# A change to a kernel

A Trainium2 kernel in raw Bass. Each change is traced through the code before it is run; then its result is given, and at the end why.

## The inputs

The reference program's inputs, by name, type and shape:

~~~text
x: float32 [8, 512, 256]
ctx_1024: float32 [8, 1024, 256]
mask_1x1xSxS2_bk1: bool [1, 1, 512, 1024]
L0_xattn_w_q: float32 [256, 1024]
L0_xattn_w_k: float32 [256, 1024]
L0_xattn_w_v: float32 [256, 1024]
L0_xattn_w_o: float32 [1024, 256]
L0_ffn_kernel: float32 [256, 256]
L0_ffn_bias: float32 [256]
L0_ffn_a: float32 [256, 16]
L0_ffn_b: float32 [16, 256]
~~~

## The kernel

This version passes the check below. Parts that the changes do not touch are left out, as marked.

~~~python
import concourse.bass as bass
from concourse import mybir
from contextlib import ExitStack
fp32 = mybir.dt.float32
fp16 = mybir.dt.float16
i32 = mybir.dt.int32
u8 = mybir.dt.uint8
ALU = mybir.AluOpType
ACT = mybir.ActivationFunctionType
AX = mybir.AxisListType
P = 128
EPS = 1e-5
# ... lines 13 to 16 left out
WINDOW = 160
REST = WINDOW - P
GROUP = P // REST
WS = 64.0
def xattn_ffn(nc, x, ctx_in, mask, w_q, w_k, w_v, w_o, kern, bias, lora_a, lora_b, out):
    B, S, D = x.shape
    K = ctx_in.shape[1]
    HD = w_q.shape[1]
    DH = 64
    H = HD // DH
# ... lines 27 to 32 stand in the diff
    xt_v = x.rearrange("b (t p) d -> (b t) p d", p=P)
    out_v = out.rearrange("b (t p) d -> b t p d", p=P)
    outt_v = out.rearrange("b (t p) d -> (b t) p d", p=P)
    ctx_v = ctx_in.rearrange("b (t p) d -> b p t d", p=P)
    ctx_rows = ctx_in.rearrange("b k d -> (b k) d")
    mask_v = mask.rearrange("a c (t p) k -> p (a c t) k", p=P)
    es = ExitStack()
    with es:
        def sb(name, shape, dt=fp32):
            return es.enter_context(nc.sbuf_tensor(name, shape, dt))
        def sem(name):
            return es.enter_context(nc.semaphore(name))
        ident = sb("ident", [P, P])
        ones_row = sb("ones_row", [1, P])
        ones_h = sb("ones_h", [P, P], fp16)
        neg_half = sb("neg_half", [P, ST])
        ffn_w = sb("ffn_w", [P, DT, D])
# ... lines 50 to 64 left out
        class Layout:
            def __init__(self):
                self.at = 0
            def take(self, shape, dt=fp32):
                n = 1
                for s in shape:
                    n *= s
                words = n if dt in (fp32, i32) else n // 2
                a = arena[:, self.at:self.at + words]
                self.at += words
                assert self.at * 4 <= ARENA, self.at * 4
                if dt != fp32:
                    a = a.bitcast(dt)
                names = [f"a{i}" for i in range(len(shape))]
                if len(shape) == 1:
                    return a
                return a.rearrange(f"p ({' '.join(names)}) -> p {' '.join(names)}",
                                   **{m: s for m, s in zip(names[1:], shape[1:])})
# ... lines 83 to 115 left out
        f_raw = Layout()
        raw_w = [f_raw.take([DT * HD]) for _ in range(4)]
        w_hi = [f.take([DT * HD], fp16) for _ in range(4)]
# ... lines 119 to 126 stand in the diff
        xT_lo = f.take([DT, S], fp16)
        cT_hi = f.take([DT, 2, WINDOW], fp16)
# ... lines 129 to 133 left out
        v_hi = [f.take([H, DH + 1], fp16) for _ in range(2)]
        v_lo = [f.take([H, DH + 1], fp16) for _ in range(2)]
        vr_hi = [f.take([NG, GROUP, DH + 1], fp16) for _ in range(2)]
        vr_lo = [f.take([NG, GROUP, DH + 1], fp16) for _ in range(2)]
# ... lines 138 to 141 left out
        penalty = an.take([K], fp16)
        key_no = an.take([K], fp16)
# ... lines 144 to 153 stand in the diff
        oT_lo = f.take([HT, P], fp16)
        x1 = f.take([D])
        x1b = f.take([D])
        x2 = f.take([D])
# ... lines 158 to 160 left out
        x_res, y = spare[:, 0:2], spare[:, 2:4]
        ln_stats = f.take([ST, 6])
# ... lines 163 to 172 stand in the diff
        gp_s = ps_a
# ... lines 174 to 181 stand in the diff
        ident_made = sem("ident_made")
        consts_made = sem("consts_made")
# ... lines 184 to 196 left out
        ffn_made = sem("ffn_made")
# ... lines 198 to 225 left out
        split_hi = sem("split_hi")
        split_lo = [sem(f"split_lo{i}") for i in range(4)]
        scaled = sem("scaled")
        ffn_split = sem("ffn_split")
        ffn_steps = sem("ffn_steps")
# ... lines 231 to 239 stand in the diff
        item_hi = sem("item_hi")
        item_done = sem("item_done")
        k_moved = sem("k_moved")
        q_moved = [sem(f"q_moved{i}") for i in range(NG)]
# ... lines 244 to 256 stand in the diff
        out_made = sem("out_made")
        out_stored = [sem(f"out_stored{i}") for i in range(2)]
# ... lines 259 to 277 left out
        def item_evacuation(eng, kind, i, j, src, copy, scale_copy):
# ... lines 279 to 286 left out
            n = 512 // DH
            return copy(g_v[:, i, j * n:(j + 1) * n, 0:DH], src[:, :].rearrange("p (h d) -> p h d", h=n))
# ... lines 289 to 348 stand in the diff
            def bank(self, i):
                return i % LANES
        W_ORDER = (1, 2, 0, 3)
        def split_low(eng, i):
            eng.wait_ge(scaled, W_ORDER.index(i) + 1)
            eng.tensor_tensor(w_lo[i], raw_w[i], w_hi[i], ALU.subtract).then_inc(split_lo[i], 1)
# ... lines 355 to 358 left out
        def ffn_weights(dve):
            steps = [0]
            def link(ins):
                steps[0] += 1
                ins.then_inc(ffn_steps, 1)
                dve.wait_ge(ffn_steps, steps[0])
            dve.wait_ge(ffn_max_all, 1)
            link(nc.vector.tensor_scalar(ffn_scale[:, 2:3], ffn_scale[:, 1:2], 1.0 / QMAX, None, ALU.mult))
            link(nc.vector.reciprocal(ffn_scale[:, 3:4], ffn_scale[:, 2:3]))
            link(nc.vector.tensor_scalar(ffn_t[:, :, :], ffn_w[:, :, :], ffn_scale[:, 3:4], ROUND, ALU.mult, ALU.add))
            link(nc.vector.tensor_scalar(ffn_w[:, :, :], ffn_t[:, :, :], ROUND, QMAX, ALU.subtract, ALU.min))
            link(nc.vector.tensor_scalar(ffn_t[:, :, :], ffn_w[:, :, :], -8.0, ffn_scale[:, 2:3], ALU.max, ALU.mult))
            dve.wait_ge(lora_made, 1)
            link(nc.vector.tensor_tensor(ffn_w[:, :, :], ffn_t[:, :, :],
                                         p_lora[:, :].rearrange("p (t n) -> p t n", t=DT), ALU.add))
            dve.wait_ge(bias_made, 1)
            link(nc.vector.tensor_copy(bias_all[:, :], p_bias[:, 0:D]))
            dve.sem_inc(ffn_made, 1)
        def fast_sp(sp):
            def move_keys(s, done):
                sp.wait_ge(item_done, done)
                dst = f_k[1 - s.par].rearrange("p (m e) i k -> p m e (i k)", e=2)
                src = k_pair.rearrange("p m i k -> p m (i k)")
                for half in range(2):
                    for e in range(2):
                        sp.dma_start(dst[half * DH:(half + 1) * DH, :, e, :],
                                     src[e * DH:(e + 1) * DH, :, :]).then_inc(k_moved, 16)
            def move_queries(s, done, grp):
                sp.wait_ge(item_done, done)
                dst = f_q[1 - s.par].rearrange("p (m e) q -> p m e q", e=2)
                m = slice(GROUP // 2 * grp, GROUP // 2 * (grp + 1))
                for e in range(2):
                    own, other = slice(e * DH, (e + 1) * DH), slice((1 - e) * DH, (2 - e) * DH)
                    sp.dma_start(dst[own, m, e, :], q_pair_hi[own, m, :]).then_inc(q_moved[grp], 16)
                    sp.dma_start(dst[other, m, e, :], q_pair_lo[own, m, :]).then_inc(q_moved[grp], 16)
            s = Start()
# ... lines 395 to 446 stand in the diff
                kind, j = name[0], int(name[1:] or 0)
                act.wait_ge(item_made, s.item(i, 1))
# ... lines 449 to 453 left out
                elif kind == "x":
                    ins = nc.scalar.activation(xT_hi[:, j, :], bank[:, :], ACT.Copy)
# ... lines 456 to 462 stand in the diff
                elif kind == "v":
                    n = H // 2
                    ins = nc.scalar.activation(v_hi[par][:, n * j:n * (j + 1), 0:DH],
                                               bank[:, :].rearrange("p (h d) -> p h d", h=n), ACT.Copy,
                                               scale=span[:, KEEP:KEEP + 1])
                elif kind == "r":
                    src = bank[:, :].rearrange("p (g e d) -> p g e d", e=GROUP, d=DH)
                    for e in range(GROUP):
                        ins = nc.scalar.activation(vr_hi[par][:, 2 * j:2 * j + 2, e, 0:DH], src[:, :, e, :],
# ... lines 472 to 487 stand in the diff
                if name == "n":
                    ins = nc.scalar.activation(x2T_hi.rearrange("p t q -> p (t q)"), bank[:, 0:D], ACT.Copy)
                else:
                    m = slice(HT // 2 * int(name[1]), HT // 2 * (int(name[1]) + 1))
                    ins = nc.scalar.activation(oT_hi[:, m, :].rearrange("p t q -> p (t q)"), bank[:, :], ACT.Copy)
                ins.then_inc(item_hi, 1)
# ... lines 494 to 542 stand in the diff
                dve.wait_ge(item_hi, s.hi_item(i, 1))
                bank = p_item[s.bank(i)]
# ... lines 545 to 563 left out
                elif kind == "r":
                    src = bank[:, :].rearrange("p (g e d) -> p g e d", e=GROUP, d=DH)
                    for e in range(GROUP):
                        ins = nc.vector.scalar_tensor_tensor(
                            out=vr_lo[par][:, 2 * j:2 * j + 2, e, 0:DH], in0=src[:, :, e, :],
                            scalar=span[:, REST_KEEP + e:REST_KEEP + e + 1],
                            in1=vr_hi[par][:, 2 * j:2 * j + 2, e, 0:DH], op0=ALU.mult, op1=ALU.subtract)
# ... lines 571 to 597 stand in the diff
                        nc.vector.memset(vr_lo[par][:, :, :, DH], 0.0)
                        nc.vector.tensor_scalar(v_hi[par][:, :, DH], ones_h[:, 0:H], span[:, KEEP:KEEP + 1], None, ALU.mult)
                        for e in range(GROUP):
# ... lines 601 to 608 stand in the diff
                    split_before = sum(other in SPLIT for other, _ in s.late[:i - len(s.proj)])
                    dve.wait_ge(item_hi, s.hi_item(len(s.proj) + split_before, 1))
                else:
                    dve.wait_ge(item_made, s.item(i, 1))
                if name[0] == "o":
                    m = slice(HT // 2 * int(name[1]), HT // 2 * (int(name[1]) + 1))
                    nc.vector.tensor_tensor(oT_lo[:, m, :].rearrange("p t q -> p (t q)"), bank[:, :],
                                            oT_hi[:, m, :].rearrange("p t q -> p (t q)"), ALU.subtract) \
                        .then_inc(item_done, 1)
                elif name == "n":
# ... lines 619 to 681 stand in the diff
            def halves(dst, terms, first=True, last=True):
                n = 3 * len(terms)
                for j, (a_hi, a_lo, b_hi, b_lo) in enumerate(terms):
                    for i, (a, c) in enumerate(((a_hi, b_hi), (a_hi, b_lo), (a_lo, b_hi))):
                        at = 3 * j + i
                        mm = nc.tensor.matmul(dst, a, c, start=(first and at == 0), stop=(last and at == n - 1))
                return mm
            def claim(s, i):
                if s.k >= 0 or i >= LANES:
                    pe.wait_ge(item_done, s.item(i, 1 - LANES))
                return p_item[s.bank(i)]
            def item(s, i, name):
# ... lines 694 to 709 stand in the diff
                    a, z = K_TILES * j, K_TILES * (j + 1)
                    for m in range(a, z):
                        cols = slice(m * P, (m + 1) * P)
# ... lines 713 to 715 left out
                elif kind == "q":
                    cols = slice(j * P, (j + 1) * P)
                    mm = halves(bank[:, :], [(wt(0, 0)[:, d, cols], wt(0, 1)[:, d, cols], xT_hi[:, d, :],
                                              xT_lo[:, d, :]) for d in range(DT)])
                else:
                    part = 0 if kind == "v" else 1
                    cols = slice(j * 512, (j + 1) * 512)
# ... lines 723 to 813 stand in the diff
            eng.wait_ge(scaled, 4)
            eng.wait_ge(split_lo[0], 1)
            eng.wait_ge(split_lo[2], 1)
            eng.wait_ge(ffn_made, 1)
            eng.wait_ge(xn_made, ST)
        def general_sp(sp):
            after_setup(sp)
            for w, src in ((wq, w_q), (wk, w_k), (wv, w_v), (wo, w_o)):
                sp.dma_start(w, src.rearrange("(t p) n -> p t n", p=P)).then_inc(w_loaded, 16)
            with sp.Fori(0, B) as b:
                sp.wait_ge(y_made, b * ST + 1)
                sp.dma_start(g_x[:, :, :], x_v[b]).then_inc(gx_loaded, 16)
                sp.dma_start(g_c[:, :, :], ctx_v[b]).then_inc(gc_loaded, 16)
                for t in range(ST):
                    sp.wait_ge(y_made, b * ST + (t + 2))
                    sp.dma_start(out_v[b, t], g_y[:, t % 2, :]).then_inc(y_stored[t % 2], 16)
            for i in range(2):
                sp.wait_ge(y_stored[i], 16 * (B * ST // 2 + 1))
        def general_pool(pool):
            after_setup(pool)
            nc.gpsimd.memset(g_v[:, :, :, DH:DH + 1], 1.0).then_inc(g_ones, 1)
            with pool.Fori(0, B) as b:
                pool.wait_ge(g_var, b * (ST + 1) + 1)
                nc.gpsimd.tensor_tensor(rstd[:, :], var_eps[:, :], neg_half[:, :], ALU.pow).then_inc(g_rstd, 1)
                for t in range(ST):
                    pool.wait_ge(g_var, b * (ST + 1) + (t + 2))
                    nc.gpsimd.tensor_tensor(rstd[:, 0:1], var_eps[:, 0:1], neg_half[:, 0:1],
                                            ALU.pow).then_inc(g_rstd, 1)
# ... lines 842 to 878 left out
                def link(ins, apart=False):
                    chain[0] += 1
                    ins.then_inc(g_dve, 1)
                    dve.wait_ge(g_dve, base + chain[0])
                    if apart:
                        nc.vector.memset(wait_slot[:, :], 0.0)
# ... lines 885 to 954 left out
        def general_pe(pe):
# ... lines 956 to 965 left out
            with pe.Fori(0, B) as b:
                for n, (kind, i, j) in enumerate(ITEMS):
                    dst = gp_t[n % 2]
# ... lines 969 to 997 left out
                def scores(u):
                    t, h = u // H, u % H
                    lo = DH * (h % 2)
                    for c in range(K // 512):
                        mm = nc.tensor.matmul(gp_s[:, u % 2, c * 512:(c + 1) * 512],
                                              g_qT[lo:lo + DH, h // 2, t * P:(t + 1) * P],
                                              g_kT[lo:lo + DH, h // 2, c * 512:(c + 1) * 512], start=True, stop=True)
                    mm.then_inc(g_scores, 1)
# ... lines 1006 to 1059 left out
        def _(sp):
# ... lines 1061 to 1067 left out
        def _(pool):
# ... lines 1069 to 1091 left out
        def _(act):
# ... lines 1093 to 1106 left out
        def _(dve):
            steps = [0]
            def link(ins):
                steps[0] += 1
                ins.then_inc(setup_dve, 1)
                dve.wait_ge(setup_dve, steps[0])
# ... lines 1113 to 1175 left out
        def _(pe):
# ... lines 1177 to 1199 left out
def kernel(**inputs):
# ... lines 1201 to 1206 left out
    for name in _INS:
        a = _np.ascontiguousarray(inputs[name])
        arrays[f"in_{name}_dram"] = a
        args.append(nc.dram_tensor(f"in_{name}_dram", a.shape, _mybir.dt.from_np(a.dtype), kind="ExternalInput").ap())
    for i, (shape, dtype) in enumerate(_OUTS):
        dt = _mybir.dt.from_np(_np.dtype(dtype))
        args.append(nc.dram_tensor(f"out_{i}_dram", shape, dt, kind="ExternalOutput").ap())
# ... lines 1214 to 1217 left out
~~~

## The check

Each version is built for the chip and then run in the instruction-level simulator with its race detector on. The run must end, and the outputs must be finite and agree with the reference within bounds. A version can fail by a data race, a semaphore race, a deadlock, NaN or inf, wrong values, a read of memory that it has not written, or a refusal by the build. The simulator fills memory that was never written with NaN and refuses most reads of bytes that still belong to an earlier tile.

## Change 1, to the kernel above

~~~diff
--- before.py
+++ after.py
@@ -27,6 +27,7 @@
     R = lora_a.shape[1]
     ST, KT, DT, HT = S // P, K // P, D // P, HD // P
     NG = H // GROUP
+    PV_BEHIND, HALF_BUFS, TURN_BUFS = 3, 3, 4
     SCALE = DH ** -0.5
     F_EXP = SCALE / (WS * WS)
     x_v = x.rearrange("b (t p) d -> b p t d", p=P)
@@ -119,8 +120,7 @@
         w_lo = [f.take([DT * HD], fp16) for _ in range(4)]
         f_ffn_hi = f.take([DT, D], fp16)
         f_ffn_lo = f.take([DT, D], fp16)
-        c_all = f.take([B, 2, D])
-        c_in = f.take([2, D])
+        c_in = [f.take([2, D]) for _ in range(2)]
         x_in = f.take([ST, D])
         xn = f.take([ST, D])
         xT_hi = f.take([DT, S], fp16)
@@ -144,10 +144,10 @@
         key_left = an.take([K], fp16)
         counts = an.take([K], fp16)
         scratch = an.take([K], fp16)
-        probs = [f.take([WINDOW, GROUP]) for _ in range(2)]
-        pT_hi = [f.take([GROUP + 1, P], fp16) for _ in range(2)]
-        pT_lo = [f.take([GROUP + 1, P], fp16) for _ in range(2)]
-        neg_max = f.take([2, GROUP])
+        probs = [f.take([GROUP, WINDOW]) for _ in range(2)]
+        p_half = [f.take([2, GROUP + 1, P], fp16) for _ in range(HALF_BUFS)]
+        pT = [f.take([2, GROUP + 1, P], fp16) for _ in range(TURN_BUFS)]
+        neg_max = [f.take([GROUP]) for _ in range(2)]
         inv_sum = [f.take([GROUP]) for _ in range(2)]
         attn = [f.take([HD]) for _ in range(2)]
         oT_hi = f.take([HT, P], fp16)
@@ -163,10 +163,14 @@
         ln_mv = f.take([ST, 2])
         ln_var = f.take([ST])
         ln_rstd = f.take([ST])
+        ln_minus = f.take([ST])
+        ln_shift = f.take([ST])
         t_stats = f.take([6])
         t_mv = f.take([2])
         t_var = f.take([1])
+        t_minus = f.take([1])
         t_rstd = f.take([1])
+        t_shift = f.take([1])
         MIXED, FIRST, END, START, T0, T1, T2, SLOT, HEAD = 0, 1, 2, 3, 4, 5, 6, 8, 10
         KEEP, REST_KEEP = 11, 12
         ps_a = es.enter_context(nc.psum_tensor("ps_a", [P, 2, 1024], fp32))
@@ -174,8 +178,8 @@
         ps_b = [es.enter_context(nc.psum_tensor(f"ps_b{i}", [P, 512], fp32)) for i in range(4)]
         gp_t = ps_b[0:2]
         gp_o, gp_w = ps_b[2], ps_b[3]
-        p_scores = ps_a[:, 0, :].rearrange("p (i n) -> p i n", i=2)
-        p_trans = ps_a[:, 1, :]
+        p_scores = [ps_a[:, i, :].rearrange("p (i n) -> p i n", i=2) for i in range(2)]
+        p_max = [p_scores[i][:, 0, 2 * WINDOW:2 * WINDOW + GROUP] for i in range(2)]
         p_out = ps_b[0]
         p_lora, p_bias = ps_b[0], ps_a[:, 1, 512:1024]
         p_item = ps_b[1:4]
@@ -231,9 +235,9 @@
         keep_made = sem("keep_made")
         x_loaded = sem("x_loaded")
         gathered = [sem(f"gathered{i}") for i in range(2)]
-        c_loaded = sem("c_loaded")
         f_chain = sem("f_chain")
         ln_var_made = sem("ln_var_made")
+        ln_pow_made = sem("ln_pow_made")
         ln_rstd_made = sem("ln_rstd_made")
         xn_made = sem("xn_made")
         item_made = sem("item_made")
@@ -244,13 +248,14 @@
         scored = sem("scored")
         max_made = sem("max_made")
         exp_made = sem("exp_made")
-        turned = sem("turned")
-        pT_hi_made = sem("pT_hi_made")
-        pT_lo_made = sem("pT_lo_made")
+        p_hi_made = sem("p_hi_made")
+        p_lo_made = sem("p_lo_made")
+        turned = [sem(f"turned{i}") for i in range(TURN_BUFS)]
         pv_made = sem("pv_made")
         attn_made = sem("attn_made")
         res_loaded = [sem(f"res_loaded{i}") for i in range(2)]
         t_var_made = sem("t_var_made")
+        t_pow_made = sem("t_pow_made")
         t_rstd_made = sem("t_rstd_made")
         x1b_made = sem("x1b_made")
         x2_made = sem("x2_made")
@@ -289,60 +294,43 @@
         NS = ST * NG
         NT = B * ST
         LAST = B * NS
-        SLOTS = LAST + 2 * NG
+        SLOTS = LAST + 3 * NG
         LANES = 3
-        PROJ = [["c", "x0"], ["x1"], ["k0", "k1"], ["k2"],
-                ["k3", "v0"], ["v1"], ["r0", "r1"], [],
-                ["q0"], ["q1"], ["q2", "q3"], [],
-                ["q4", "q5"], ["q6"], ["q7"], []]
-        LATE = [[("o0", 1)], [("n", 2), ("o1", 1)], [("f", 2)], [("w", 1)]]
+        PROJ = [["c", "x0"], ["x1"], ["k0", "k1"], ["k2", "k3"],
+                ["q0", "q1"], [], ["q2"], ["q3"],
+                ["q4", "q5"], [], ["q6"], ["q7"],
+                ["v0", "v1"], [], ["r0"], ["r1"]]
+        LATE = [[("n", 3)], [("f", 3), ("w", 2)], [("o0", 1)], [("o1", 1)]]
         K_TILES = 2
         ALL_PROJ = [i for slot in PROJ for i in slot]
-        AHEAD = "q5"
         SPLIT = ("o0", "o1", "n")
-        LOOP_AT, LOOP_END = 2 * NG, 2 * NG + 2 * NS * ((B - 2) // 2)
         def slot_items(k):
             proj = PROJ[k % NS] if k < LAST - NS else []
             late = [(name, k // NG - back) for name, back in LATE[k % NG] if 0 <= k // NG - back < NT]
             return proj, late
-        def items_before(k):
-            n = hi = len(ALL_PROJ)
-            for j in range(k):
-                proj, late = slot_items(j)
-                n, hi = n + len(proj) + len(late), hi + len(proj) + sum(name in SPLIT for name, _ in late)
-            return n, hi
-        PAIR_ITEMS, PAIR_HI = [items_before(LOOP_AT + 2 * NS)[i] - items_before(LOOP_AT)[i] for i in range(2)]
-        assert all(sum(map(len, slot_items(k))) <= LANES for k in range(SLOTS))
-        assert PAIR_ITEMS % LANES == 0
+        items_at, hi_at = [len(ALL_PROJ)], [len(ALL_PROJ)]
+        for k in range(SLOTS):
+            proj, late = slot_items(k)
+            assert len(proj) + len(late) <= LANES
+            items_at.append(items_at[k] + len(proj) + len(late))
+            hi_at.append(hi_at[k] + len(proj) + sum(name in SPLIT for name, _ in late))
         class Slot:
-            def __init__(self, k, turn=None):
-                self.k, self.turn = k, turn
+            def __init__(self, k):
+                self.k = k
                 self.u, self.batch, self.par = k % NS, k // NS, k // NS % 2
                 self.t, self.g = self.u // NG, self.u % NG
                 self.proj, self.late = slot_items(k)
                 self.norm_ahead = k < LAST - 2 * NS
             def before(self):
-                return Slot(self.k - 1, self.turn)
+                return Slot(self.k - 1)
             def bank(self, i):
-                return (items_before(self.k)[0] + i) % LANES
-            def per_pair(self, n, first):
-                return first if self.turn is None else self.turn * n + first
-            def slots(self, each, more=0):
-                return self.per_pair(2 * NS * each, self.k * each + more)
-            def batches(self, each, more):
-                return self.per_pair(2 * each, self.batch * each + more)
-            def tiles(self, tile, each, more):
-                return self.per_pair(2 * ST * each, tile * each + more)
+                return (items_at[self.k] + i) % LANES
             def item(self, i, more=0):
-                return self.per_pair(PAIR_ITEMS, items_before(self.k)[0] + i + more)
+                return items_at[self.k] + i + more
             def hi_item(self, i, more=0):
-                return self.per_pair(PAIR_HI, items_before(self.k)[1] + i + more)
-        def all_slots(eng, run):
-            for k in range(SLOTS):
-                run(Slot(k))
-        class Start(Slot):
-            def __init__(self):
-                self.k, self.turn, self.batch, self.par, self.proj = -1, None, -1, 1, ALL_PROJ
+                return hi_at[self.k] + i + more
+        class Start:
+            k, batch, par, proj = -1, -1, 1, ALL_PROJ
             def item(self, i, more=0):
                 return i + more
             hi_item = item
@@ -395,52 +383,91 @@
             sp.wait_ge(xn_made, ST)
             sp.dma_start(x_in, x_v[1]).then_inc(x_loaded, 16)
             move_keys(s, ALL_PROJ.index("k3") + 1)
-            sp.wait_ge(gathered[1], 16 * 2 * (B - 1))
-            sp.dma_start(c_in, c_all[:, 1]).then_inc(c_loaded, 16)
             for grp in range(NG):
                 move_queries(s, ALL_PROJ.index(f"q{GROUP // 2 * (grp + 1) - 1}") + 1, grp)
+            def turn_probs(k):
+                sp.wait_ge(p_lo_made, k + 1)
+                if k >= TURN_BUFS:
+                    sp.wait_ge(pv_made, k - TURN_BUFS + 1)
+                sp.dma_start_transpose(
+                    pT[k % TURN_BUFS].rearrange("p i h q -> p (i h) q"),
+                    p_half[k % HALF_BUFS].rearrange("p i h q -> p (i h q)")).then_inc(turned[k % TURN_BUFS], 16)
             def slot(s):
-                if "k3" in s.proj:
-                    move_keys(s, s.item(len(s.proj)))
+                if s.k < LAST:
+                    turn_probs(s.k)
+                if s.k >= 1:
+                    b = s.before()
+                    if "k3" in b.proj:
+                        move_keys(b, b.item(len(b.proj)))
+                    for grp in range(NG):
+                        if f"q{GROUP // 2 * (grp + 1) - 1}" in b.proj:
+                            move_queries(b, b.item(len(b.proj)), grp)
                 if s.u == 8 and s.norm_ahead:
-                    sp.wait_ge(xn_made, s.batches(ST, 2 * ST))
-                    sp.dma_start(x_in, x_v[s.per_pair(2, s.batch + 2)]).then_inc(x_loaded, 16)
-                    sp.dma_start(c_in, c_all[:, s.per_pair(2, s.batch + 2)]).then_inc(c_loaded, 16)
-                for grp in range(NG):
-                    if f"q{GROUP // 2 * (grp + 1) - 1}" in s.proj:
-                        move_queries(s, s.item(len(s.proj)), grp)
-                tile = s.k // NG
-                if s.g == 2 and s.k < LAST:
+                    sp.wait_ge(xn_made, ST * (s.batch + 2))
+                    sp.dma_start(x_in, x_v[s.batch + 2]).then_inc(x_loaded, 16)
+                tile = s.k // NG - 1
+                if s.g == 2 and 0 <= tile < NT:
                     if tile >= 2:
-                        sp.wait_ge(t_var_made, s.tiles(tile, 1, -1))
-                    sp.dma_start(x_res[:, tile % 2], xt_v[s.tiles(tile, 1, 0)]).then_inc(res_loaded[tile % 2], 16)
-                if s.g == 3 and tile >= 2:
-                    sp.wait_ge(out_made, s.tiles(tile, 1, -1))
-                    sp.dma_start(outt_v[s.tiles(tile, 1, -2)], y[:, tile % 2]).then_inc(out_stored[tile % 2], 16)
-            all_slots(sp, slot)
+                        sp.wait_ge(t_var_made, tile - 1)
+                    sp.dma_start(x_res[:, tile % 2], xt_v[tile]).then_inc(res_loaded[tile % 2], 16)
+                tile = s.k // NG - 3
+                if s.g == 3 and 0 <= tile:
+                    sp.wait_ge(out_made, tile + 1)
+                    sp.dma_start(outt_v[tile], y[:, tile % 2]).then_inc(out_stored[tile % 2], 16)
+            for k in range(SLOTS):
+                slot(Slot(k))
             for i in range(2):
-                sp.wait_ge(out_stored[i], 16 * (B * ST // 2 + 1))
+                sp.wait_ge(out_stored[i], 16 * (NT // 2 + 1))
         def fast_pool(pool):
-            for b in range(B):
+            def gather(b):
                 for j in range(2):
                     nc.gpsimd.indirect_dma_start(
-                        out=c_in[:, j, :] if b == 0 else c_all[:, b, j, :], out_offset=None, in_=ctx_rows,
+                        out=c_in[b % 2][:, j, :], out_offset=None, in_=ctx_rows,
                         in_offset=bass.IndirectOffsetOnAxis(ap=key_rows[:, b, j:j + 1], axis=0)) \
-                        .then_inc(gathered[min(b, 1)], 16)
+                        .then_inc(gathered[b % 2], 16)
             def norm(n):
                 pool.wait_ge(ln_var_made, n)
-                nc.gpsimd.tensor_tensor(ln_rstd, ln_var, neg_half[:, :], ALU.pow).then_inc(ln_rstd_made, 1)
+                nc.gpsimd.tensor_tensor(ln_rstd, ln_var, neg_half[:, :], ALU.pow).then_inc(ln_pow_made, 1)
+                pool.wait_ge(ln_pow_made, n - 1)
+                nc.gpsimd.tensor_tensor(ln_shift, ln_minus, ln_rstd, ALU.mult).then_inc(ln_rstd_made, 1)
+            def split_probs(k):
+                pool.wait_ge(exp_made, k + 1)
+                if k >= HALF_BUFS:
+                    old = k - HALF_BUFS
+                    pool.wait_ge(turned[old % TURN_BUFS], 16 * (old // TURN_BUFS + 1))
+                pr = probs[k % 2]
+                main, rest = pr[:, :, 0:P], pr[:, :, P:WINDOW].rearrange("p e k -> p k e")
+                def half(i):
+                    h = p_half[k % HALF_BUFS]
+                    return h[:, i, 0:GROUP, :], h[:, i, GROUP, :].rearrange("p (k e) -> p k e", e=GROUP)
+                (hi_main, hi_rest), (lo_main, lo_rest) = half(0), half(1)
+                nc.gpsimd.tensor_copy(hi_main, main).then_inc(p_hi_made, 1)
+                nc.gpsimd.tensor_copy(hi_rest, rest).then_inc(p_hi_made, 1)
+                pool.wait_ge(p_hi_made, 2 * k + 1)
+                nc.gpsimd.tensor_tensor(lo_main, main, hi_main, ALU.subtract)
+                pool.wait_ge(p_hi_made, 2 * k + 2)
+                nc.gpsimd.tensor_tensor(lo_rest, rest, hi_rest, ALU.subtract).then_inc(p_lo_made, 1)
+            gather(0)
+            gather(1)
             split_low(nc.gpsimd, 3)
             norm(2)
             def slot(s):
-                if s.g == 0 and s.k >= 2 * NG:
-                    tile = s.k // NG - 2
-                    pool.wait_ge(t_var_made, s.tiles(tile, 1, 1))
-                    nc.gpsimd.tensor_tensor(t_rstd, t_var, neg_half[:, 0:1], ALU.pow).then_inc(t_rstd_made, 1)
+                if s.k < LAST:
+                    split_probs(s.k)
+                tile = s.k // NG - 2
+                if s.g == 2 and 0 <= tile < NT:
+                    pool.wait_ge(t_var_made, tile + 1)
+                    nc.gpsimd.tensor_tensor(t_rstd, t_var, neg_half[:, 0:1], ALU.pow).then_inc(t_pow_made, 1)
+                    pool.wait_ge(t_pow_made, tile + 1)
+                    nc.gpsimd.tensor_tensor(t_shift, t_minus, t_rstd, ALU.mult).then_inc(t_rstd_made, 1)
                     nc.gpsimd.tensor_tensor(x1b, x1, bias_all[:, :], ALU.add).then_inc(x1b_made, 1)
+                if s.u == 1 and s.norm_ahead:
+                    pool.wait_ge(item_made, 1 if s.batch == 0 else items_at[s.k - 1 - NS] + 1)
+                    gather(s.batch + 2)
                 if s.u == 11 and s.norm_ahead:
-                    norm(s.batches(1, 3))
-            all_slots(pool, slot)
+                    norm(s.batch + 3)
+            for k in range(SLOTS):
+                slot(Slot(k))
         def fast_act(act):
             def item(s, i, name):
                 par = 1 - s.par
@@ -456,7 +483,7 @@
                 elif kind == "k":
                     a, z = K_TILES * j, K_TILES * (j + 1)
                     if j == 0 and s.k >= 0:
-                        act.wait_ge(k_moved, s.batches(64, 64))
+                        act.wait_ge(k_moved, 64 * (s.batch + 1))
                     ins = nc.scalar.activation(
                         k_pair[:, a:z, 0, :],
                         bank[:, 0:(z - a) * WINDOW].rearrange("p (m k) -> p m k", m=z - a), ACT.Copy)
@@ -472,16 +499,22 @@
                                                    ACT.Copy, scale=span[:, REST_KEEP + e:REST_KEEP + e + 1])
                 else:
                     if j % 2 == 0 and s.k >= 0:
-                        act.wait_ge(q_moved[j // 2], s.batches(64, 64))
+                        act.wait_ge(q_moved[j // 2], 64 * (s.batch + 1))
                     ins = nc.scalar.activation(q_pair_hi[:, j, :], bank[:, :], ACT.Copy)
                 ins.then_inc(item_hi, 1)
-            def exps(s):
-                act.wait_ge(max_made, s.slots(1, 2))
+            def exps(k):
+                act.wait_ge(max_made, k + 1)
+                if k >= 2:
+                    act.wait_ge(p_lo_made, k - 1)
                 for h in range(GROUP):
-                    ins = nc.scalar.activation(probs[(s.k + 1) % 2][:, :, h],
-                                               p_scores[:, h // 2, h % 2 * WINDOW:(h % 2 + 1) * WINDOW], ACT.Exp,
-                                               bias=neg_max[:, 1, h:h + 1], scale=F_EXP)
+                    ins = nc.scalar.activation(probs[k % 2][:, h, :],
+                                               p_scores[k % 2][:, h // 2, h % 2 * WINDOW:(h % 2 + 1) * WINDOW],
+                                               ACT.Exp, bias=neg_max[k % 2][:, h:h + 1], scale=F_EXP)
                 ins.then_inc(exp_made, 1)
+            def norm_apply(t, n):
+                act.wait_ge(ln_rstd_made, n)
+                nc.scalar.activation(xn[:, t, :], x_in[:, t, :], ACT.Identity, bias=ln_shift[:, t:t + 1],
+                                     scale=ln_rstd[:, t:t + 1]).then_inc(xn_made, 1)
             def tail_item(s, i, name):
                 act.wait_ge(item_made, s.item(i, 1))
                 bank = p_item[s.bank(i)]
@@ -494,49 +527,52 @@
             s = Start()
             for i, name in enumerate(ALL_PROJ):
                 item(s, i, name)
-                if name == "k3":
+                if name == "q1":
+                    for t in range(ST):
+                        norm_apply(t, 2)
+                if name == "q5":
+                    exps(0)
+                if name == "v1":
                     act.wait_ge(ffn_made, 1)
                     nc.scalar.activation(f_ffn_hi, ffn_w[:, :, :], ACT.Copy).then_inc(split_hi, 1)
-                if name == AHEAD:
-                    exps(s)
             def slot(s):
-                if s.k < LAST:
-                    act.wait_ge(turned, s.slots(1, 1))
-                    nc.scalar.activation(pT_hi[s.k % 2].rearrange("p h q -> p (h q)"),
-                                         p_trans[:, 0:(GROUP + 1) * P], ACT.Copy).then_inc(pT_hi_made, 1)
+                for name, tile in s.late:
+                    if name == "n":
+                        act.wait_ge(t_rstd_made, tile + 1)
+                        nc.scalar.activation(x2, x1, ACT.Identity, bias=t_shift[:, :], scale=t_rstd[:, :]) \
+                            .then_inc(x2_made, 1)
                 if s.k < LAST - 1:
-                    exps(s)
+                    exps(s.k + 1)
                 for i, name in enumerate(s.proj):
                     item(s, i, name)
                 for i, (name, _) in enumerate(s.late):
                     if name in SPLIT:
                         tail_item(s, len(s.proj) + i, name)
-            all_slots(act, slot)
+                if s.norm_ahead and s.u >= NS - ST:
+                    norm_apply(s.u - (NS - ST), s.batch + 3)
+            for k in range(SLOTS):
+                slot(Slot(k))
         def fast_dve(dve):
             links = [0]
-            def link(s, ins):
+            def link(ins):
                 links[0] += 1
                 ins.then_inc(f_chain, 1)
-                dve.wait_ge(f_chain, s.per_pair(PAIR_LINKS, links[0]))
-            PAIR_LINKS = 2 * (NS * 2 + 2 * ST + 2)
+                dve.wait_ge(f_chain, links[0])
             start = Start()
             dve.sem_inc(out_stored[0], 16)
             dve.sem_inc(out_stored[1], 16)
-            def norm_stats(s, t, n):
+            def norm_stats(t, n):
                 dve.wait_ge(x_loaded, n)
                 ins = nc.vector.bn_stats(ln_stats[:, t, :], x_in[:, t, :])
                 if t == ST - 1:
-                    link(s, ins)
-            def norm_var(s):
+                    link(ins)
+            def norm_var():
                 nc.vector.memset(wait_slot[:, :], 0.0)
                 for t in range(ST):
                     ins = nc.vector.bn_aggr(ln_mv[:, t, :], ln_stats[:, t, :])
-                link(s, ins)
+                link(ins)
+                nc.vector.tensor_scalar(ln_minus, ln_mv[:, :, 0], -1.0, None, ALU.mult)
                 nc.vector.tensor_scalar(ln_var, ln_mv[:, :, 1], EPS, None, ALU.add).then_inc(ln_var_made, 1)
-            def norm_apply(t, n):
-                dve.wait_ge(ln_rstd_made, n)
-                nc.vector.tensor_scalar(xn[:, t, :], x_in[:, t, :], ln_mv[:, t, 0:1], ln_rstd[:, t:t + 1],
-                                        ALU.subtract, ALU.mult).then_inc(xn_made, 1)
             def item(s, i, name):
                 par = 1 - s.par
                 kind, j = name[0], int(name[1:] or 0)
@@ -571,27 +607,20 @@
                 else:
                     ins = nc.vector.tensor_tensor(q_pair_lo[:, j, :], bank[:, :], q_pair_hi[:, j, :], ALU.subtract)
                 ins.then_inc(item_done, 1)
-            def maxima(s):
-                dve.wait_ge(scored, s.slots(1, 2))
-                link(s, nc.vector.tensor_reduce(
-                    neg_max[:, 0, :].rearrange("p (i e) -> p i e", i=2),
-                    p_scores[:, :, 0:2 * WINDOW].rearrange("p i (e k) -> p i e k", e=2), AX.X, ALU.max, negate=True))
-                nc.vector.tensor_scalar(neg_max[:, 1, :], neg_max[:, 0, :], F_EXP, None, ALU.mult) \
-                    .then_inc(max_made, 1)
+            def maxima(k):
+                dve.wait_ge(scored, k + 1)
+                link(nc.vector.tensor_reduce(
+                    p_max[k % 2].rearrange("p (i e) -> p i e", i=2),
+                    p_scores[k % 2][:, :, 0:2 * WINDOW].rearrange("p i (e k) -> p i e k", e=2), AX.X, ALU.max,
+                    negate=True))
+                nc.vector.tensor_scalar(neg_max[k % 2], p_max[k % 2], F_EXP, None, ALU.mult).then_inc(max_made, 1)
             split_low(nc.vector, 1)
             for i, name in enumerate(ALL_PROJ):
                 item(start, i, name)
                 if name == "k3":
-                    ffn_weights(dve)
-                    dve.wait_ge(split_hi, 5)
-                    nc.vector.tensor_tensor(f_ffn_lo, ffn_w[:, :, :], f_ffn_hi, ALU.subtract).then_inc(ffn_split, 1)
-                if name == "v1":
                     for t in range(ST):
-                        norm_stats(start, t, 32)
-                    norm_var(start)
-                if name == "q1":
-                    for t in range(ST):
-                        norm_apply(t, 2)
+                        norm_stats(t, 32)
+                    norm_var()
                 if name == "q2":
                     for par in range(2):
                         nc.vector.memset(v_lo[par][:, :, DH], 0.0)
@@ -601,8 +630,12 @@
                             ins = nc.vector.tensor_scalar(vr_hi[par][:, :, e, DH], ones_h[:, 0:NG],
                                                           span[:, REST_KEEP + e:REST_KEEP + e + 1], None, ALU.mult)
                     ins.then_inc(keep_made, 1)
-                if name == AHEAD:
-                    maxima(start)
+                if name == "q5":
+                    maxima(0)
+                if name == "q7":
+                    ffn_weights(dve)
+            dve.wait_ge(split_hi, 5)
+            nc.vector.tensor_tensor(f_ffn_lo, ffn_w[:, :, :], f_ffn_hi, ALU.subtract).then_inc(ffn_split, 1)
             def tail_item(s, i, name, tile):
                 bank = p_item[s.bank(i)]
                 if name in SPLIT:
@@ -619,63 +652,52 @@
                     nc.vector.tensor_tensor(x2T_lo.rearrange("p t q -> p (t q)"), bank[:, 0:D],
                                             x2T_hi.rearrange("p t q -> p (t q)"), ALU.subtract).then_inc(item_done, 1)
                 elif name == "w":
-                    dve.wait_ge(res_loaded[tile % 2], s.per_pair(16 * ST, 16 * (tile // 2 + 1)))
+                    dve.wait_ge(res_loaded[tile % 2], 16 * (tile // 2 + 1))
                     nc.vector.scalar_tensor_tensor(out=x1, in0=bank[:, 0:D], scalar=1.0 / (WS * WS),
                                                    in1=x_res[:, tile % 2], op0=ALU.mult, op1=ALU.add) \
                         .then_inc(item_done, 1)
                     dve.wait_ge(item_done, s.item(i, 1))
-                    link(s, nc.vector.bn_stats(t_stats, x1))
+                    link(nc.vector.bn_stats(t_stats, x1))
                     nc.vector.memset(wait_slot[:, :], 0.0)
-                    link(s, nc.vector.bn_aggr(t_mv, t_stats))
+                    link(nc.vector.bn_aggr(t_mv, t_stats))
+                    nc.vector.tensor_scalar(t_minus, t_mv[:, 0:1], -1.0, None, ALU.mult)
                     nc.vector.tensor_scalar(t_var, t_mv[:, 1:2], EPS, None, ALU.add).then_inc(t_var_made, 1)
                 else:
-                    dve.wait_ge(x1b_made, s.tiles(tile, 1, 1))
-                    dve.wait_ge(out_stored[tile % 2], s.per_pair(16 * ST, 16 * (tile // 2 + 1)))
+                    dve.wait_ge(x1b_made, tile + 1)
+                    dve.wait_ge(out_stored[tile % 2], 16 * (tile // 2 + 1))
                     nc.vector.tensor_tensor(y[:, tile % 2], bank[:, 0:D], x1b, ALU.add).then_inc(out_made, 1)
-                    dve.wait_ge(out_made, s.tiles(tile, 1, 1))
+                    dve.wait_ge(out_made, tile + 1)
                     dve.sem_inc(item_done, 1)
             def slot(s):
-                for name, tile in s.late:
-                    if name == "n":
-                        dve.wait_ge(t_rstd_made, s.tiles(tile, 1, 1))
-                        nc.vector.tensor_scalar(x2, x1, t_mv[:, 0:1], t_rstd, ALU.subtract, ALU.mult) \
-                            .then_inc(x2_made, 1)
-                if 2 <= s.k <= LAST + 1:
-                    k = s.k - 2
+                k = s.k - PV_BEHIND - 1
+                if 0 <= k < LAST:
                     out_bank = p_out[:, 0:GROUP * (DH + 1)].rearrange("p (h d) -> p h d", h=GROUP)
-                    dve.wait_ge(pv_made, s.slots(1, -1))
-                    link(s, nc.vector.reciprocal(inv_sum[k % 2], out_bank[:, :, DH]))
+                    dve.wait_ge(pv_made, k + 1)
+                    link(nc.vector.reciprocal(inv_sum[k % 2], out_bank[:, :, DH]))
                     nc.vector.tensor_tensor(
                         attn[k // NG % 2][:, k % NG * GROUP * DH:(k % NG + 1) * GROUP * DH]
                         .rearrange("p (h d) -> p h d", h=GROUP),
                         out_bank[:, :, 0:DH], inv_sum[k % 2].unsqueeze(2).broadcast_to([P, GROUP, DH]), ALU.mult) \
                         .then_inc(attn_made, 1)
-                b = s.before()
+                b = s.before() if s.k >= 1 else None
                 first = 1
-                if s.k >= 1:
+                if b:
                     for i, name in enumerate(b.proj[:first]):
                         item(b, i, name)
                 if s.k < LAST - 1:
-                    maxima(s)
-                if s.k >= 1:
+                    maxima(s.k + 1)
+                if b:
                     for i, name in enumerate(b.proj[first:]):
                         item(b, first + i, name)
                     for i, (name, tile) in enumerate(b.late):
                         tail_item(b, len(b.proj) + i, name, tile)
-                if s.k < LAST:
-                    dve.wait_ge(pT_hi_made, s.slots(1, 1))
-                    nc.vector.tensor_tensor(pT_lo[s.k % 2].rearrange("p h q -> p (h q)"),
-                                            p_trans[:, 0:(GROUP + 1) * P],
-                                            pT_hi[s.k % 2].rearrange("p h q -> p (h q)"), ALU.subtract) \
-                        .then_inc(pT_lo_made, 1)
                 if s.norm_ahead and s.u in (9, 10):
                     for t in range(ST // 2 * (s.u - 9), ST // 2 * (s.u - 8)):
-                        norm_stats(s, t, s.batches(16, 16 * 3))
+                        norm_stats(t, 16 * (s.batch + 3))
                 if s.norm_ahead and s.u == 11:
-                    norm_var(s)
-                if s.norm_ahead and s.u >= NS - ST:
-                    norm_apply(s.u - (NS - ST), s.batches(1, 3))
-            all_slots(dve, slot)
+                    norm_var()
+            for k in range(SLOTS):
+                slot(Slot(k))
         def fast_pe(pe):
             def wt(i, half):
                 return (w_hi, w_lo)[half][i].rearrange("p (t n) -> p t n", t=HT if i == 3 else DT)
@@ -694,16 +716,14 @@
                 kind, j = name[0], int(name[1:] or 0)
                 bank = claim(s, i)
                 if kind == "c":
-                    if s.k < 0:
-                        pe.wait_ge(gathered[0], 16 * 2)
-                    else:
-                        pe.wait_ge(c_loaded, s.batches(16, 16))
+                    b = s.batch + 1
+                    pe.wait_ge(gathered[b % 2], 32 * (b // 2 + 1))
                     for d in range(DT):
                         for part in range(2):
                             mm = nc.tensor.transpose(bank[:, (2 * d + part) * P:(2 * d + part + 1) * P],
-                                                     c_in[:, part, d * P:(d + 1) * P], ident[:, :])
+                                                     c_in[b % 2][:, part, d * P:(d + 1) * P], ident[:, :])
                 elif kind == "x":
-                    pe.wait_ge(xn_made, s.batches(ST, 2 * ST))
+                    pe.wait_ge(xn_made, ST * (s.batch + 2))
                     for t in range(ST):
                         mm = nc.tensor.transpose(bank[:, t * P:(t + 1) * P], xn[:, t, j * P:(j + 1) * P], ident[:, :])
                 elif kind == "k":
@@ -723,91 +743,81 @@
                     mm = halves(bank[:, :], [(cT_hi[:, d, part, 0:P], cT_lo[:, d, part, 0:P], wt(2, 0)[:, d, cols],
                                               wt(2, 1)[:, d, cols]) for d in range(DT)])
                 mm.then_inc(item_made, 1)
-            def scores(s):
-                k = s.k + 1
+            def scores(k):
                 par, t, grp = k // NS % 2, k % NS // NG, k % NG
                 if t == 0:
-                    pe.wait_ge(q_moved[grp], s.per_pair(128, 64 * (k // NS + 1)))
+                    pe.wait_ge(q_moved[grp], 64 * (k // NS + 1))
                     if grp == 0:
-                        pe.wait_ge(k_moved, s.per_pair(128, 64 * (k // NS + 1)))
+                        pe.wait_ge(k_moved, 64 * (k // NS + 1))
+                if k >= 2:
+                    pe.wait_ge(exp_made, k - 1)
                 for i in range(2):
                     for e in range(2):
                         h = grp * GROUP + 2 * i + e
                         for half in range(2):
-                            mm = nc.tensor.matmul(p_scores[:, i, e * WINDOW:(e + 1) * WINDOW],
+                            mm = nc.tensor.matmul(p_scores[k % 2][:, i, e * WINDOW:(e + 1) * WINDOW],
                                                   f_q[par][:, h, t * P:(t + 1) * P], f_k[par][:, h, half, :],
                                                   start=(half == 0), stop=(half == 1))
                 mm.then_inc(scored, 1)
+            def weighted_values(k):
+                par, grp = k // NS % 2, k % NG
+                pe.wait_ge(turned[k % TURN_BUFS], 16 * (k // TURN_BUFS + 1))
+                if k >= 1:
+                    pe.wait_ge(attn_made, k)
+                hi, lo, cols = pT[k % TURN_BUFS][:, 0], pT[k % TURN_BUFS][:, 1], DH + 1
+                halves(p_out[:, 0:GROUP * cols],
+                       [(hi[:, GROUP, :], lo[:, GROUP, :], vr_hi[par][:, grp].rearrange("p e d -> p (e d)"),
+                         vr_lo[par][:, grp].rearrange("p e d -> p (e d)"))], last=False)
+                for e in range(GROUP):
+                    h = grp * GROUP + e
+                    mm = halves(p_out[:, e * cols:(e + 1) * cols],
+                                [(hi[:, e, :], lo[:, e, :], v_hi[par][:, h, :], v_lo[par][:, h, :])],
+                                first=False, last=(e == GROUP - 1))
+                mm.then_inc(pv_made, 1)
             start = Start()
             for i, name in enumerate(ALL_PROJ):
                 if name in ("k0", "v0", "q0"):
                     pe.wait_ge(split_lo[{"k0": 1, "v0": 2, "q0": 0}[name]], 1)
                 item(start, i, name)
-                if name == AHEAD:
-                    scores(start)
+                if name == "q5":
+                    scores(0)
+            pe.wait_ge(ffn_made, 1)
+            scores(1)
             pe.wait_ge(keep_made, 1)
             pe.wait_ge(split_lo[3], 1)
             pe.wait_ge(ffn_split, 1)
             def tail_item(s, i, name, tile):
                 bank = claim(s, i)
                 if name[0] == "o":
-                    pe.wait_ge(attn_made, s.slots(1, -2 if name == "o0" else -1))
+                    pe.wait_ge(attn_made, NG * tile + (2 if name == "o0" else 4))
                     for m in range(HT // 2):
                         c = int(name[1]) * HT // 2 + m
                         mm = nc.tensor.transpose(bank[:, m * P:(m + 1) * P],
                                                  attn[tile % 2][:, c * P:(c + 1) * P], ident[:, :])
                 elif name == "w":
-                    between = slot_items(s.k - 1)
-                    pe.wait_ge(item_done, s.item(0, -len(between[0] + between[1])))
+                    pe.wait_ge(item_done, items_at[s.k - 1])
                     mm = halves(bank[:, 0:D], [(oT_hi[:, m, :], oT_lo[:, m, :], wt(3, 0)[:, m, :],
                                                 wt(3, 1)[:, m, :]) for m in range(HT)])
                 elif name == "n":
-                    pe.wait_ge(x2_made, s.tiles(tile, 1, 1))
+                    pe.wait_ge(x2_made, tile + 1)
                     for d in range(DT):
                         mm = nc.tensor.transpose(bank[:, d * P:(d + 1) * P], x2[:, d * P:(d + 1) * P], ident[:, :])
                 else:
-                    after = len(slot_items(s.k - 1)[1]) - 1
-                    pe.wait_ge(item_done, s.item(0, -after))
+                    pe.wait_ge(item_done, items_at[s.k])
                     mm = halves(bank[:, 0:D], [(x2T_hi[:, d, :], x2T_lo[:, d, :], f_ffn_hi[:, d, :],
                                                 f_ffn_lo[:, d, :]) for d in range(DT)])
                 mm.then_inc(item_made, 1)
             def slot(s):
-                if s.k < LAST:
-                    pe.wait_ge(exp_made, s.slots(1, 1))
-                if s.k < LAST - 1:
-                    scores(s)
-                if s.k < LAST:
-                    if s.k >= 1:
-                        pe.wait_ge(pT_lo_made, s.slots(1, 0))
-                    pr = probs[s.k % 2]
-                    for h in range(GROUP):
-                        nc.tensor.transpose(p_trans[:, h * P:(h + 1) * P], pr[:, 0:P, h], ident[:, :])
-                    nc.tensor.transpose(p_trans[:, GROUP * P:(GROUP + 1) * P],
-                                        pr[:, P:WINDOW, :].rearrange("p k e -> p (k e)"), ident[:, :]) \
-                        .then_inc(turned, 1)
-                if 1 <= s.k <= LAST:
-                    k = s.k - 1
-                    par, grp = k // NS % 2, k % NG
-                    hi, lo, dst = pT_hi[k % 2], pT_lo[k % 2], p_out
-                    cols = DH + 1
-                    if s.k == LAST:
-                        pe.wait_ge(pT_lo_made, LAST)
-                    if s.k >= 2:
-                        pe.wait_ge(attn_made, s.slots(1, -1))
-                    halves(dst[:, 0:GROUP * cols],
-                           [(hi[:, GROUP, :], lo[:, GROUP, :], vr_hi[par][:, grp].rearrange("p e d -> p (e d)"),
-                             vr_lo[par][:, grp].rearrange("p e d -> p (e d)"))], last=False)
-                    for e in range(GROUP):
-                        h = grp * GROUP + e
-                        mm = halves(dst[:, e * cols:(e + 1) * cols],
-                                    [(hi[:, e, :], lo[:, e, :], v_hi[par][:, h, :], v_lo[par][:, h, :])],
-                                    first=False, last=(e == GROUP - 1))
-                    mm.then_inc(pv_made, 1)
+                if s.k < LAST - 2:
+                    scores(s.k + 2)
+                if 0 <= s.k - PV_BEHIND < LAST:
+                    weighted_values(s.k - PV_BEHIND)
                 for i, name in enumerate(s.proj):
                     item(s, i, name)
                 for i, (name, tile) in enumerate(s.late):
                     tail_item(s, len(s.proj) + i, name, tile)
-            all_slots(pe, slot)
+            for k in range(SLOTS):
+                slot(Slot(k))
         def after_setup(eng):
             for i in range(4):
                 eng.wait_ge(raw_loaded[i], 16)
~~~

### Trace

1. Hunks in order.
- Constants `PV_BEHIND, HALF_BUFS, TURN_BUFS = 3, 3, 4`.
- `c_all` goes; `c_in` becomes two buffers.
- `probs` becomes [GROUP, WINDOW]; `p_half` x3 and `pT` x4 are fp16 [2, 5, 128]; `neg_max` x2.
- New `ln_minus`, `ln_shift`, `t_minus`, `t_shift`.
- `p_scores` splits over both halves of `ps_a`, with `p_max` in columns 320:324; `p_trans` goes.
- Semaphores: `turned` x4, `p_hi_made`, `p_lo_made`, `ln_pow_made`, `t_pow_made`; `c_loaded` and `pT_*_made` go.
- `PROJ`, `LATE`, `SLOTS` and `Slot` counts are rewritten.
- SP gains `dma_start_transpose`; Pool gains `split_probs` and gathers per batch; ACT takes the norm applications; DVE loses `pT_lo`; PE runs scores two ahead and values three behind.

2. Shapes. WINDOW 160 gives REST 32 and GROUP 4. Eight q items, 16 slots and two x items fit H=16, NG=4, ST=4, NS=16, DT=2. Items per slot, proj plus late: u0 2+1, u1 1+2, u2 2+1, u3 2+1, u4 2+1, u5 0+2, u8 2+1, u12 2+1. None exceeds `LANES`.

3. Space. `p_half` and `pT` take 7*640=4480 words against 1280 for the old `pT_*`; `c_in` adds 512 words; `c_all` frees 512*B. ARENA and some of the layout lines are left out, so the total cannot be formed. What overlays `an` is also left out; the new buffers' first writes follow `exps(0)`, hence the gathered keys.

4. Transpose layout. Input is [128 q, 10*128] fp16, output [128, 10, 128], so block e holds keys by queries. `hi_rest` stores column k*4+e, the row order of the old "p k e -> p (k e)". The Trainium skill asks for HWDGE, 2-byte data, SBUF destination and a partition count that is a multiple of 16; SP, fp16 and 128 meet these. It also asks for 32-byte alignment: printed sizes such as 520 and 320 words keep it, but the starting offset is unseen. Could two transpose streams corrupt each other? Only SP issues them, and the gathers do not transpose.

5. Probability ring. exps(k) rewrites `probs[k%2]` after `p_lo_made` k-1, which is split k-2. split(k) rewrites `p_half[k%3]` after `turned[(k-3)%4]` reaches 16*((k-3)//4+1); at k=3 that is `turned[0]`>=16, at k=7 `turned[0]`>=32. The transpose of k rewrites `pT[k%4]` after `pv_made` k-3, the values of k-4. A later transpose on `turned[(k-3)%4]` is k+1, which needs `p_lo_made` k+2, so it cannot serve an earlier wait.

6. Inside split(k): does lo read hi before all Q7 cores finish? `pool.wait_ge(p_hi_made, 2 * k + 1)` and then 2k+2 precede the readers. lo_main carries no increment, but each core takes its share of lo_rest after lo_main, so lo_rest's completion covers both.

7. Score banks. scores(k) writes banks 2(k%2) and 2(k%2)+1 after `exp_made` k-1. exps(k-2) waited `max_made`, so DVE has also left those banks and `neg_max[k%2]` is free. `p_max` lies outside 0:320, and its reader follows the `link`. A possible collision is `p_bias` in bank 3: scores(0) uses only 0 and 1, and `pe.wait_ge(ffn_made, 1)` stands before scores(1). `p_out` shares `p_lora`'s bank, but the `ffn_split` wait comes first.

8. Start order. DVE runs `ffn_weights` after q7; ACT's `ffn_made` wait follows v1, and DVE's `split_hi` 5 wait follows all items. PE does not need ffn until its items are issued. ACT's norm after q1 needs Pool's norm(2), from DVE after k3, from SP's x load after `xn_made` ST. None returns to ACT q2. norm(2) itself waits `ln_pow_made` 1, made by its own pow; norm(3) waits 2.

9. Does removing `c_all` let a gather overwrite a live `c_in`? Batch b's slot u=1 gathers b+2 after item 1 (b=0), or after `items_at[(b-1)*16]+1`: the c item that read that same buffer. PE waits 32*(b//2+1), both DMAs. `norm_ahead` bounds b+2 at B-1.

10. Normalisation. `ln_minus` precedes `ln_var`'s increment on DVE, and both follow a link. ACT rewrites xn at u=12..15, after its own x1 item, whose `item_made` says PE has read xn. SP reloads `x_in` after `xn_made` ST*(batch+2), so `ln_rstd` and `ln_shift` are also spent before the next stats.

11. Tail of tile t: o0 slot 4t+6, o1 4t+7, w 4t+9, Pool rstd 4t+10, n 4t+12, f 4t+13, store 4t+15. o0 needs `attn_made` 4t+2 and o1 4t+4, made at DVE slots 4t+5 and 4t+7. w's `items_at[4t+8]` includes o1; f's `items_at[4t+13]` includes n. x1 is rewritten by w(t+1) after f(t), which waited `x1b_made`, and after n(t), which implies ACT's x2 read. Last tile: f at LAST+9, DVE LAST+10, store LAST+11, with SLOTS=LAST+12.

12. Values. wv(0) at slot 3 follows `ffn_split`, issued by DVE after r1. For batch b+1, wv at slot 16(b+1)+3 follows f at slot 16(b+1)+1, whose `items_at` covers r1 of the slot before. The overwriting v item at u=12 comes after the old batch's last value matmul, in PE slot u=2.

13. Projections: batch 0 slot 2, k0 is the fourth item and its claim needs the c item done; q0, the eighth, needs five done, so x0 and x1. Queries move at SP slots 5, 8, 9 and 12, before scores(16) at PE slot 14.

14. Cycle test, middle slot k: PE wv(k-3) waits attn(k-4), first in DVE slot k, which needs pv(k-4) from PE slot k-1. DVE maxima(k+1) needs scores from PE slot k-1. ACT exps(k+1) needs split(k-1). Pool at 4t+10 waits DVE slot 4t+10, which needs PE 4t+9. SP at 4t+15 waits DVE 4t+14. Every edge points to an earlier slot or an earlier place.

15. Weighing. No race, cycle or stale read appears in the printed lines. The riskiest new access is the transpose writing `pT[k % TURN_BUFS]`, closed by `sp.wait_ge(pv_made, k - TURN_BUFS + 1)`. Arena room and transpose alignment remain unseen. A pass is forecast.

Verdict before the run: it passes the check (chance of passing: 77 in 100).

### Result

The version passed the check. It also gave the right result on a Trainium2 chip.

## Why change 1 passed

A near version failed with a data race:

~~~text
RaceCondition: Single-core race (core 0)
WRITE(out_0_dram) without proper synchronization with prior op WRITE(out_0_dram) that updates out_stored1 to 272, but this WRITE only waited on out_stored1 >= 256. Both are SDMA packets (numbered per (queue, engine) ring, over the whole run, in the order their producers registered them): prior is packets on HWDGE queue of SP (qSPDynamicHW) engines 0,1,2,3,4,5,6,7,8,9,10,11,12,13,14,15 (#364 on engine 0); current is packets on HWDGE queue of SP (qSPDynamicHW) engines 0,1,2,3,4,5,6,7,8,9,10,11,12,13,14,15 (#365 on engine 0): same ring (engine 0), but no packet from #364 up to (not including) #36 [cut]
[cut]
~~~

From that version to this one:

~~~diff
--- before.py
+++ after.py
@@ -417,6 +417,4 @@
             for k in range(SLOTS):
                 slot(Slot(k))
-            sp.wait_ge(out_made, NT)
-            sp.dma_start(outt_v[NT - 1], y[:, (NT - 1) % 2]).then_inc(out_stored[(NT - 1) % 2], 16)
             for i in range(2):
                 sp.wait_ge(out_stored[i], 16 * (NT // 2 + 1))
~~~

The easiest place to break is the end of the pipeline, where each store moved from two tiles back to three. With `SLOTS = LAST + 3 * NG` and NG = 4, the last slot is LAST + 11, so `tile = s.k // NG - 3` reaches NT - 1 there. `sp.dma_start(outt_v[tile], y[:, tile % 2])` therefore stores each tile exactly once, after `sp.wait_ge(out_made, tile + 1)`.

The near version kept a store of `outt_v[NT - 1]` after the loop, so the last tile was written twice. Its wait, `sp.wait_ge(out_made, NT)`, says that y is ready, not that the first store landed. In the message the prior write takes `out_stored1` to 272, while the second is ordered only past 256. DVE's preset 16 and sixteen odd tiles make 272, so NT = 32. The 256 likely reaches SP through `out_made`, since DVE waited `16 * (tile // 2 + 1)` = 256 for tile 31.

The rule comes from the message and from the Trainium skill's DMA page: two DMAs on one queue or ring that write the same rows are not ordered by that queue; a wait on the first one's completion semaphore orders them. Without the two lines, no second write of that tile exists, and the closing wait `16 * (NT // 2 + 1)` = 272 covers the one store.

The trace in hindsight. The forecast was right. Step 11 decided the near version's point: f at LAST+9, DVE LAST+10, store LAST+11, SLOTS LAST+12, so the loop itself stores the last tile. It did not count the closing `out_stored` wait, which is 272 for the odd tiles.

Step 12 has one false phrase, "covers r1 of the slot before": r1 stands in slot 16b+15 and f in 16b+17, two slots later; the cover still holds.

Step 3's phrase that the new buffers' first writes follow `exps(0)` holds for `p_half` and `pT`, but not for the second `c_in`, which `gather(1)` fills at Pool's start, nor for `ln_minus`, which DVE writes in `norm_var` after k3.

Steps 3 and 4 rested on left-out lines for the overlay, the arena total and the starting offset. The pass settles that this build fits, and the chip's right result supports the transpose placement.

To carry over. When a software pipeline's loop is lengthened so that it drains its own last tiles, count the last slot's tile index and check that no leftover store after the loop writes the same rows without a wait on the first store's completion semaphore.
